# A change to a kernel

A Trainium2 kernel in Tile. Each change is traced through the code before it is run; then its result is given, and at the end why.

## The inputs

The reference program's inputs, by name, type and shape:

~~~text
x: float32 [128, 64, 256]
adj: float32 [64, 64]
L0_gnn_Wg0: float32 [256, 256]
L0_gnn_bg0: float32 [256]
L0_gnn_Wg1: float32 [256, 256]
L0_gnn_bg1: float32 [256]
L0_gnn_Wih: float32 [4, 1024, 256]
L0_gnn_Whh: float32 [4, 1024, 256]
L0_gnn_bih: float32 [4, 1024]
L0_gnn_bhh: float32 [4, 1024]
L1_gnn_W1: float32 [512, 256]
L1_gnn_b1: float32 [512]
L1_gnn_g1: float32 [512]
L1_gnn_be1: float32 [512]
L1_gnn_W2: float32 [256, 512]
L1_gnn_b2: float32 [256]
L1_gnn_g2: float32 [256]
L1_gnn_be2: float32 [256]
L2_gnn_W_lin: float32 [256, 256]
L2_gnn_W_val: float32 [256, 256]
L2_gnn_a: float32 [4, 64]
L2_gnn_W_out: float32 [256, 256]
L2_gnn_src: int32 [512]
L2_gnn_dst: int32 [512]
L3_gnn_W1: float32 [256, 128]
L3_gnn_b1: float32 [128]
L3_gnn_W2: float32 [128, 256]
L3_gnn_b2: float32 [256]
~~~

## The kernel

This version passes the check below. Parts that the changes do not touch are left out, as marked.

~~~python
from contextlib import ExitStack
import concourse.bass as bass
import concourse.tile as tile
from concourse import mybir
from concourse._compat import with_exitstack
F32 = mybir.dt.float32
I32 = mybir.dt.int32
AF = mybir.ActivationFunctionType
ALU = mybir.AluOpType
AX = mybir.AxisListType
PSUM = bass.MemoryType.PSUM
N = 64
NB = 128
D = 256
P = 128
E = 512
NT = NB * N // P
EPS = 2.0 ** -24
SAFMIN = 2.0 ** -126
BIG = 1.0e4
LEAF = 16
QL_FIRST = 32
QL_CHUNK = 16
QL_ROUNDS = 28
# ... lines 25 to 47 left out
def const_array():
    import numpy as np
    blocks = _const_blocks()
    at, pos = 0, {}
    for k, v in blocks.items():
        pos[k] = (at, v.shape[1])
        at += v.shape[1]
    return np.concatenate(list(blocks.values()), axis=1), pos
CONST_POS = const_array()[1]
CONST_COLS = sum(w for _, w in CONST_POS.values())
def u(ap):
    return ap.bitcast(I32)
class Eigh:
    def __init__(self, tc, keep, tmp, psum, consts, ident, ones):
        self.tc, self.nc = tc, tc.nc
        self.keep, self.tmp, self.psum = keep, tmp, psum
        self.ident, self.ones = ident[:N, :N], ones[:N, :N]
        self.consts = consts
        self.junk = keep.tile([N, N], F32, tag="junk", name="junk")
    def c(self, name):
        at, w = CONST_POS[name]
        return self.consts[:, at : at + w]
    def t(self, tag, w=1, bufs=None):
        return self.tmp.tile([N, w], F32, tag=tag, name=tag, bufs=bufs)
    def ps(self, w=N, rows=N):
        return self.psum.tile([P, 512], F32, tag="eps", name="eps")[:rows, :w]
    def tt(self, o, a, b, op):
        self.nc.vector.tensor_tensor(o, a, b, op)
    def mul(self, o, a, b):
        self.tt(o, a, b, ALU.mult)
    def ts(self, o, a, s1, op0, s2=None, op1=ALU.bypass):
        if s2 is None:
            self.nc.vector.tensor_scalar(o, a, s1, None, op0)
        else:
            self.nc.vector.tensor_scalar(o, a, s1, s2, op0, op1)
    def stt(self, o, a, s, b, op0, op1):
        self.nc.vector.scalar_tensor_tensor(o, a, s, b, op0, op1)
    def dot(self, acc, a, b):
        w = a.free_size()
        self.nc.vector.tensor_tensor_reduce(
            out=self.junk[:, :w], in0=a, in1=b, scale=1.0, scalar=0.0,
            op0=ALU.mult, op1=ALU.add, accum_out=acc,
        )
    def put(self, o, mask, data):
        self.nc.vector.copy_predicated(o, u(mask), data)
    def copy(self, o, a):
        self.nc.vector.tensor_copy(o, a)
    def recip(self, o, a):
        self.nc.vector.reciprocal(o, a)
    def mm(self, o, lhsT, rhs):
        self.nc.tensor.matmul(o, lhsT, rhs, start=True, stop=True)
    def twice_sqrt(self, o, h):
        w = h.free_size()
        s, r = self.t("sq_s", w), self.t("sq_r", w)
        self.nc.scalar.activation(s, h, AF.Sqrt)
        self.recip(r, s)
        if w == 1:
            self.stt(o, h, r, s, ALU.mult, ALU.add)
        else:
            self.mul(r, h, r)
            self.tt(o, r, s, ALU.add)
    def abs(self, o, a):
        self.stt(o, a, -1.0, a, ALU.mult, ALU.max)
    def half_sign(self, o, a):
        self.ts(o, a, 0.0, ALU.is_ge, 0.5, ALU.subtract)
    def rows_of(self, o, col, n):
        dg, ps = self.t("dg", N), self.ps(n)
        self.ts(dg[:, :n], self.c(f"diag{n}"), col, ALU.mult)
        self.mm(ps, self.c(f"same{n}"), dg[:, :n])
        self.copy(o, ps)
    def blocks(self, o, x, n, masks):
        for g in range(N // n):
            self.ts(o[:, g * n : (g + 1) * n], x, masks[:, g : g + 1], ALU.mult)
    def transposed(self, o, x):
        ps = self.ps()
        self.nc.tensor.transpose(ps, x, self.ident)
        self.copy(o, ps)
# ... lines 125 to 165 left out
        last, ps = self.t("x"), self.ps(1)
# ... lines 167 to 173 left out
        self.nc.vector.tensor_reduce(m1, drow, AX.X, ALU.max, apply_absolute_value=True)
# ... lines 175 to 186 left out
        for o, src in ((d16, drow), (e16, e)):
# ... lines 188 to 194 left out
        dr, er = self.t("dr", LEAF), self.t("er", LEAF)
# ... lines 196 to 205 left out
    def ql_first(self, d, e, neg, l):
        L = LEAF
        ad, e2, dd, act = (self.t(k, L) for k in ("ad", "e2", "dd", "act"))
        iota = self.c("iota")[:, :L]
# ... lines 210 to 218 left out
    def ql_step(self, d, e, Z, flip, neg):
        L = LEAF
        iota = self.c("iota")[:, :L]
        T = self.t
# ... lines 223 to 248 left out
        dl, dn, dm, el = (T(k) for k in ("dl", "dn", "dm", "el"))
# ... lines 250 to 316 left out
        a, c, x1, x2, sm, df, rt, r1, r2 = (
            T(k) for k in ("va", "vc", "vx1", "vx2", "vsm", "vdf", "vrt", "vr1", "vr2")
        )
# ... lines 320 to 341 left out
        cc, ct, same, one = (T(k) for k in ("vcc", "vct", "vsame", "vone"))
# ... lines 343 to 387 left out
    def leaf_ql(self, d, e, Z, flip):
        tc, nc = self.tc, self.nc
        neg = self.keep.tile([N, LEAF], F32, tag="neg", name="neg")
        left = self.keep.tile([1, 1], I32, tag="left", name="left")
        def unfinished(at_most):
            l, ps = self.t("l"), self.ps(1, 1)
            self.ql_first(d, e, neg, l)
            self.ts(l, l, 50.0, ALU.is_lt)
            self.mm(ps, self.ones[:, 0:1], l)
            self.nc.vector.tensor_scalar(left, ps, 0.5, float(at_most), ALU.is_gt, ALU.mult)
            return nc.values_load(left[0:1, 0:1], min_val=0, max_val=at_most)
# ... lines 399 to 405 left out
    def merge(self, n, Qbd, dcol, erow, Qout, lam):
        T, nc = self.t, self.nc
        diag, same = self.c(f"diag{n}"), self.c(f"same{n}")
        iota = self.c("iota")[:, :n]
# ... lines 410 to 421 left out
        drow, rank, cmp, eq = T("drow", N)[:, :n], T("rank"), T("cmp", N)[:, :n], T("eq", N)[:, :n]
# ... lines 423 to 432 left out
        ps = self.ps(n)
# ... lines 434 to 436 left out
        QT = T("mQT", N)
        self.transposed(QT, Qbd)
        ps = self.ps(n)
# ... lines 440 to 446 left out
        ps = self.ps(n)
# ... lines 448 to 450 left out
        self.nc.vector.tensor_reduce(m1, ds, AX.X, ALU.max, apply_absolute_value=True)
# ... lines 452 to 517 left out
        dcE, kc, nk = T("dcE", bufs=1), T("kc", bufs=1), T("nk")
# ... lines 519 to 531 left out
        both = T("both", N, bufs=1)[:, :n]
# ... lines 533 to 537 left out
        mid, den, sm, ng = T("mid"), T("den", N)[:, :n], T("smr"), T("ng")
        lo, hw, org = T("lo", bufs=1), T("hw", bufs=1), T("org", bufs=1)
        def below(o, at):
            self.ts(den, dd, at, ALU.subtract)
            self.recip(den, den)
            self.dot(sm, den, zk)
            self.ts(o, sm, rho, ALU.mult, -1.0, ALU.is_lt)
# ... lines 545 to 558 left out
        for _ in range(80):
# ... lines 560 to 569 left out
        DT = T("DT", N)[:, :n]
        self.block_transpose(DT, delta, n)
        num, dn = T("num", N)[:, :n], T("dnm", N)[:, :n]
# ... lines 573 to 607 left out
        S = T("S", N)[:, :n]
# ... lines 609 to 612 left out
        ps = self.ps(n)
        self.mm(ps, bt, S)
        self.copy(Qout, ps)
    def block_transpose(self, o, x, n):
        if n == 32:
            self.nc.vector.transpose(o, x)
        else:
            self.transposed(o, x)
    def run(self, A, U, UT):
        k = self.keep
        QT = k.tile([N, 2, N], F32, tag="QT", name="QT")
        e = k.tile([N, N], F32, tag="e", name="e")
        dcol = k.tile([N, 1], F32, tag="dcol", name="dcol")
        d16 = k.tile([N, LEAF], F32, tag="d16", name="d16")
        e16 = k.tile([N, LEAF], F32, tag="e16", name="e16")
        Z = k.tile([N, LEAF], F32, tag="Z", name="Z")
        flip = k.tile([N, 1], F32, tag="flip", name="flip")
# ... lines 630 to 633 left out
        bd = k.tile([N, N], F32, tag="qbd", name="qbd")
        Q32 = k.tile([N, 32], F32, tag="q32", name="q32")
        Q64 = k.tile([N, 2, N], F32, tag="q64", name="q64")
        lam = k.tile([N, 1], F32, tag="lam", name="lam")
        lam2 = k.tile([N, 1], F32, tag="lam2", name="lam2")
# ... lines 639 to 649 left out
def inv_sqrt(nc, pool, o, h):
    s = pool.tile(list(h.shape), F32, tag="is_s", name="is_s")
    r = pool.tile(list(h.shape), F32, tag="is_r", name="is_r")
    nc.scalar.activation(s, h, AF.Sqrt)
    nc.vector.reciprocal(r, s)
    nc.vector.tensor_tensor(r, r, h, ALU.mult)
    nc.vector.tensor_tensor(r, r, s, ALU.add)
    nc.vector.reciprocal(r, r)
    nc.vector.tensor_scalar(o, r, 2.0, None, ALU.mult)
class Norm:
    def __init__(self, nc, pool, X, n):
        self.nc, self.pool, self.X, self.n = nc, pool, X, n
        self.todo = []
    def add(self, t, src):
        nc = self.nc
        if not self.todo:
            self.mv = self.pool.tile([P, self.n, 2], F32, tag="ln_mv", name="ln_mv")
        st = self.pool.tile([P, 6], F32, tag="ln_st", name="ln_st")
        nc.vector.tensor_tensor(self.X[:, t, :], src, self.X[:, t, :], ALU.add)
        nc.vector.bn_stats(st, self.X[:, t, :])
        nc.vector.bn_aggr(self.mv[:, len(self.todo), :], st)
        self.todo.append(t)
        if len(self.todo) == self.n:
            self.flush()
    def flush(self):
        nc, n = self.nc, len(self.todo)
        v = self.pool.tile([P, self.n], F32, tag="ln_v", name="ln_v")
        rs = self.pool.tile([P, self.n], F32, tag="ln_rs", name="ln_rs")
        nc.vector.tensor_scalar(v[:, :n], self.mv[:, :n, 1], 1e-5, None, ALU.add)
        inv_sqrt(nc, self.pool, rs[:, :n], v[:, :n])
        for k, t in enumerate(self.todo):
            x = self.X[:, t, :]
            nc.vector.tensor_scalar(x, x, self.mv[:, k, 0:1], rs[:, k : k + 1], ALU.subtract, ALU.mult)
        self.todo = []
@with_exitstack
def tile_adj_resnorm(ctx: ExitStack, tc: tile.TileContext, I: dict, out: bass.AP, layers: int = 4):
    nc = tc.nc
    v, s, te = nc.vector, nc.scalar, nc.tensor
    const = ctx.enter_context(tc.tile_pool(name="const", bufs=1))
    def load(name, shape, src, eng=nc.sync, dtype=F32):
        t = const.tile(shape, dtype, tag=name, name=name)
        eng.dma_start(t, src)
        return t
    ident = load("ident", [P, P], I["ident"])
    cst = load("cst", [N, CONST_COLS], I["consts"])
    bda = const.tile([P, P], F32, tag="bda", name="bda")
    v.memset(bda, 0.0)
    for b in range(2):
        nc.sync.dma_start(bda[b * N : (b + 1) * N, b * N : (b + 1) * N], I["adjT"])
    X = const.tile([P, NT, D], F32, tag="X", name="X")
    xt = I["x"].rearrange("(t b) n d -> (b n) t d", b=2)
    for g in range(8):
        (nc.sync if g % 2 else nc.gpsimd).dma_start(X[:, 8 * g : 8 * g + 8, :], xt[:, 8 * g : 8 * g + 8, :])
    adj = load("adj", [N, N], I["adj"], s)
    kio = lambda w: w.rearrange("(k p) f -> p k f", p=P)
    wg0 = load("wg0", [P, 2, D], kio(I["Wg0"]), s)
    wg1 = load("wg1", [P, 2, D], kio(I["Wg1"]), s)
    bg0 = load("bg0", [1, D], I["bg0"], s)
    bg1 = load("bg1", [1, D], I["bg1"], s)
    ones = const.tile([P, P], F32, tag="ones", name="ones")
    v.memset(ones, 1.0)
    bdah = const.tile([P, P], F32, tag="bdah", name="bdah")
    bdu = const.tile([P, P], F32, tag="bdu", name="bdu")
    bdut = const.tile([P, P], F32, tag="bdut", name="bdut")
    rsrow = const.tile([1, 4, P], F32, tag="rsrow", name="rsrow")
    with tc.tile_pool(name="ek", bufs=1) as ek, tc.tile_pool(name="et", bufs=2) as et, tc.tile_pool(
        name="eps", bufs=6, space=PSUM
    ) as eps:
        def col(tag):
            return ek.tile([P, 1], F32, tag=tag, name=tag)
        def psum(rows, w):
            return eps.tile([P, 512], F32, tag="eps", name="eps")[:rows, :w]
        cs_, deg, dg, jk = col("cs_"), col("deg"), col("dg"), ek.tile([P, P], F32, tag="jk", name="jk")
        v.tensor_reduce(cs_, bda, AX.X, ALU.add)
        ps = psum(P, 1)
        te.matmul(ps, bda, ones[:, 0:1], start=True, stop=True)
        v.tensor_tensor(deg, ps, cs_, ALU.add)
        v.tensor_tensor(jk, bda, ident, ALU.mult)
        v.tensor_reduce(dg, jk, AX.X, ALU.add)
        v.tensor_tensor(deg, deg, dg, ALU.subtract)
        ps = psum(1, P)
        te.matmul(ps, ones[:, 0:1], bda, start=True, stop=True)
        for k in range(4):
            v.tensor_copy(rsrow[:, k, :], ps)
        deg1, dinv, dv = col("deg1"), col("dinv"), ek.tile([P, P], F32, tag="dv_", name="dv_")
        v.tensor_scalar(deg1, deg, 1.0, None, ALU.add)
        inv_sqrt(nc, et, dinv, deg1)
        v.tensor_scalar(dv, ident, dinv, None, ALU.mult)
        ps = psum(P, P)
        te.matmul(ps, ones, dv, start=True, stop=True)
        v.tensor_tensor(jk, bda, ident, ALU.add)
        v.scalar_tensor_tensor(bdah, jk, dinv, ps, ALU.mult, ALU.mult)
        dpos, A = col("dpos"), ek.tile([N, N], F32, tag="A", name="A")
        v.tensor_scalar(dpos, deg, 0.0, None, ALU.is_gt)
        v.tensor_scalar(deg1, deg, 1e-30, None, ALU.max)
        inv_sqrt(nc, et, dinv, deg1)
        v.tensor_tensor(dinv, dinv, dpos, ALU.mult)
        v.tensor_scalar(dv, ident, dinv, None, ALU.mult)
        dr = psum(N, N)
        te.matmul(dr, ones[:N, :N], dv[:N, :N], start=True, stop=True)
        ps = psum(N, N)
        te.transpose(ps, adj, ident[:N, :N])
        v.tensor_tensor(A, adj, ps, ALU.add)
        v.tensor_scalar(jk[:N, :N], ident[:N, :N], deg[:N], None, ALU.mult)
        v.scalar_tensor_tensor(A, A, -0.5, jk[:N, :N], ALU.mult, ALU.add)
        v.scalar_tensor_tensor(A, A, dinv[:N], dr, ALU.mult, ALU.mult)
        U = ek.tile([P, N], F32, tag="U", name="U")
        UT = ek.tile([P, N], F32, tag="UT", name="UT")
        if layers > 3:
            Eigh(tc, ek, et, eps, cst, ident, ones).run(A, U, UT)
            for bd, m in ((bdu, U), (bdut, UT)):
                v.memset(bd, 0.0)
                for b in range(2):
                    r = slice(b * N, (b + 1) * N)
                    v.tensor_copy(bd[r, r], m[r, :])
    with tc.tile_pool(name="lw", bufs=1) as lw, tc.tile_pool(name="l0", bufs=1) as l0, tc.tile_pool(
        name="l0s", bufs=2
    ) as sm, tc.tile_pool(name="l0p", bufs=8, space=PSUM) as pp:
        G = 4 * D
        wih = lw.tile([P, 4, 2, G], F32, tag="wih", name="wih")
        whh = lw.tile([P, 3, 2, G], F32, tag="whh", name="whh")
        for p in range(4):
            nc.sync.dma_start(wih[:, p], kio(I["WihT"][p]))
            if p:
                nc.gpsimd.dma_start(whh[:, p - 1], kio(I["WhhT"][p]))
        bl = lw.tile([P, 4, 8], F32, tag="bl", name="bl")
        bh = lw.tile([P, 4, 8], F32, tag="bh", name="bh")
# ... lines 777 to 779 left out
        TG, BG = 8, 16
        W = TG * P
        ln = Norm(nc, sm, X, TG)
        for g in range(NT // TG):
            axT = l0.tile([P, 2, W], F32, tag="ay", name="axT")
            for k in range(2):
                for q in range(2):
                    ps = pp.tile([P, 512], F32, tag="ps", name="ps")
                    for j in range(4):
                        te.matmul(ps[:, j * P : (j + 1) * P], X[:, g * TG + q * 4 + j, k * P : (k + 1) * P],
                                  bda, start=True, stop=True)
                    v.tensor_copy(axT[:, k, q * 512 : (q + 1) * 512], ps)
            h1 = l0.tile([P, 2, W], F32, tag="h1", name="h1")
            for c in range(2):
                for q in range(2):
                    ps = pp.tile([P, 512], F32, tag="ps", name="ps")
                    for k in range(2):
                        te.matmul(ps, wg0[:, k, c * P : (c + 1) * P], axT[:, k, q * 512 : (q + 1) * 512],
                                  start=(k == 0), stop=False)
                    te.matmul(ps, bg0[:, c * P : (c + 1) * P], rsrow.rearrange("o a b -> o (a b)"),
                              start=False, stop=True)
                    s.activation(h1[:, c, q * 512 : (q + 1) * 512], ps, AF.Relu)
            y2 = l0.tile([P, TG, D], F32, tag="ay", name="y2")
            for j in range(TG):
                ps = pp.tile([P, 512], F32, tag="ps", name="ps")[:, :D]
# ... lines 805 to 808 left out
            H = l0.tile([P, 2, W], F32, tag="H", name="H", bufs=2)
            for c in range(2):
                for q in range(2):
                    ps = pp.tile([P, 512], F32, tag="ps", name="ps")
# ... lines 813 to 817 left out
            for p in range(1, 5):
                nw = N // p
                nb = 8 if p == 1 else BG
                for b0 in range(0, BG, nb):
                    M = nb * nw
                    def at(c, k):
                        return Hb[:, c, b0 : b0 + nb, k : k + (nw - 1) * p + 1 : p]
                    cst_ = l0.tile([P, 2, 512], F32, tag="lc", name="lc", bufs=2)
                    hst = None
                    for k in range(p):
                        gates = {}
                        for gt in (0, 1, 3, 2):
                            if gt == 1 and k == 0:
                                continue
                            gates[gt] = l0.tile([P, 2, 512], F32, tag="gate", name="gate", bufs=6)
                            for c in range(2):
                                o = gt * 2 + c
                                ps = pp.tile([P, 512], F32, tag="ps", name="ps")[:, :M]
# ... lines 836 to 853 left out
                        if k < p - 1:
                            hst = l0.tile([P, 2, 512], F32, tag="lh", name="lh", bufs=2)
                            v.tensor_tensor(hst[:, :, :M], go, gg, ALU.mult)
                        else:
                            for c in range(2):
                                bw = lambda a: a[:, c, :].rearrange("p (b w) -> p b w", b=nb)
                                v.tensor_tensor(at(c, k), bw(go), bw(gg), ALU.mult)
            for j in range(TG):
                ps = pp.tile([P, 512], F32, tag="ps", name="ps")[:, :D]
                for c in range(2):
                    te.transpose(ps[:, c * P : (c + 1) * P], H[:, c, j * P : (j + 1) * P], ident)
                ln.add(g * TG + j, ps)
    def finish():
        nc.sync.dma_start(out.rearrange("(t b) n d -> (b n) t d", b=2), X)
    if layers == 1:
        return finish()
    with tc.tile_pool(name="l1w", bufs=1) as lw, tc.tile_pool(name="l1s", bufs=2) as sm, tc.tile_pool(
        name="l1p", bufs=6, space=PSUM
    ) as pp:
        def lload(name, shape, src, eng=nc.sync):
            t = lw.tile(shape, F32, tag=name, name=name)
            eng.dma_start(t, src)
            return t
        w1 = lload("w1", [P, 2, 512], kio(I["W1T"]))
        w2 = lload("w2", [P, 4, D], kio(I["W2T"]))
        vec1 = lload("vec1", [P, 3, 4], I["vec1"], s)
        vec2 = lload("vec2", [P, 3, 2], I["vec2"], s)
        NQ = NT // 4
        AT = lw.tile([P, 2, NT * P], F32, tag="AT", name="AT")
        st1 = lw.tile([P, 4, NQ, 6], F32, tag="st1", name="st1")
        st2 = lw.tile([P, 2, NQ, 6], F32, tag="st2", name="st2")
        def first(c, q):
            ps = pp.tile([P, 512], F32, tag="ps", name="ps")
            for k in range(2):
                te.matmul(ps, w1[:, k, c * P : (c + 1) * P], AT[:, k, q * 512 : (q + 1) * 512],
                          start=(k == 0), stop=(k == 1))
            return ps
        def affine(tag, st, vec, n):
            mv = sm.tile([P, n, 2], F32, tag=tag + "mv", name=tag + "mv")
            for c in range(n):
                v.bn_aggr(mv[:, c, :], st[:, c].rearrange("p q k -> p (q k)"))
            sc = lw.tile([P, n], F32, tag=tag + "sc", name=tag + "sc")
            sh = lw.tile([P, n], F32, tag=tag + "sh", name=tag + "sh")
            t = sm.tile([P, n], F32, tag=tag + "t", name=tag + "t")
            v.tensor_scalar(t, mv[:, :, 1], 1e-5, None, ALU.add)
            inv_sqrt(nc, sm, sc, t)
            v.tensor_tensor(sc, sc, vec[:, 1, :], ALU.mult)
            v.tensor_tensor(t, mv[:, :, 0], vec[:, 0, :], ALU.add)
            v.tensor_tensor(t, vec[:, 0, :], t, ALU.subtract)
            v.tensor_tensor(t, t, sc, ALU.mult)
            v.tensor_tensor(sh, t, vec[:, 2, :], ALU.add)
            return sc, sh
        for q in range(NQ):
            for k in range(2):
                ps = pp.tile([P, 512], F32, tag="ps", name="ps")
                for j in range(4):
                    te.matmul(ps[:, j * P : (j + 1) * P], X[:, q * 4 + j, k * P : (k + 1) * P], bdah,
                              start=True, stop=True)
                s.copy(AT[:, k, q * 512 : (q + 1) * 512], ps)
            for c in range(4):
                v.bn_stats(st1[:, c, q, :], first(c, q))
        sc1, sh1 = affine("n1", st1, vec1, 4)
        for q in range(NQ):
            h = sm.tile([P, 4, 512], F32, tag="h", name="h")
            for c in range(4):
                s.activation(h[:, c, :], first(c, q), AF.Relu, bias=sh1[:, c : c + 1], scale=sc1[:, c : c + 1])
            for c in range(2):
                ps = pp.tile([P, 512], F32, tag="ps", name="ps")
# ... lines 922 to 925 left out
        sc2, sh2 = affine("n2", st2, vec2, 2)
        ln = Norm(nc, sm, X, 8)
        for q in range(NQ):
            y = sm.tile([P, 2, 512], F32, tag="y", name="y")
            for c in range(2):
                s.activation(y[:, c, :], AT[:, c, q * 512 : (q + 1) * 512], AF.Identity,
                             bias=sh2[:, c : c + 1], scale=sc2[:, c : c + 1])
            for j in range(4):
                ps = pp.tile([P, 512], F32, tag="ps", name="ps")[:, :D]
                for c in range(2):
                    te.transpose(ps[:, c * P : (c + 1) * P], y[:, c, j * P : (j + 1) * P], ident)
                ln.add(q * 4 + j, ps)
    if layers == 2:
        return finish()
    with tc.tile_pool(name="l2w", bufs=1) as lw, tc.tile_pool(name="l2s", bufs=2) as sm, tc.tile_pool(
        name="l2p", bufs=2, space=PSUM
    ) as pp:
        pmod = lw.tile([P, 1], F32, tag="pmod", name="pmod")
        s.dma_start(pmod, I["pmod"])
        heads = lw.tile([P, P], F32, tag="heads", name="heads")
        s.dma_start(heads, I["heads"])
        acol = lw.tile([P, 2], F32, tag="acol", name="acol")
        s.dma_start(acol, I["acol"])
        wqv = lw.tile([P, 2, 2 * D], F32, tag="wqv", name="wqv")
        nc.sync.dma_start(wqv, kio(I["WqvT"]))
        wo = lw.tile([P, 2, D], F32, tag="wo", name="wo")
        nc.sync.dma_start(wo, kio(I["WoT"]))
        ei = lw.tile([P, 2, E], I32, tag="ei", name="ei")
        for k, name in enumerate(("src", "dst")):
            nc.gpsimd.dma_start(ei[:, k, :], I[name].partition_broadcast(P))
        ef = lw.tile([P, 2, E], F32, tag="ef", name="ef")
        v.tensor_copy(ef, ei)
        OS = lw.tile([P, E], F32, tag="OS", name="OS")
        OD = lw.tile([P, E], F32, tag="OD", name="OD")
        v.tensor_scalar(OS, ef[:, 0, :], pmod, None, ALU.is_equal)
        v.tensor_scalar(OD, ef[:, 1, :], pmod, None, ALU.is_equal)
        GG = lw.tile([P, E], F32, tag="GG", name="GG")
        v.tensor_tensor(GG, OS, OD, ALU.add)
        de = lw.tile([P, 4], I32, tag="de", name="de")
        nc.gpsimd.dma_start(de, I["dcols"])
        def_ = lw.tile([P, 4], F32, tag="def", name="def")
        v.tensor_copy(def_, de)
        iot = lw.tile([P, N], F32, tag="iot", name="iot")
        nc.gpsimd.dma_start(iot, I["iota"])
        ED = lw.tile([P, 4, N], F32, tag="ED", name="ED")
        for k in range(4):
            v.tensor_scalar(ED[:, k, :], iot, def_[:, k : k + 1], None, ALU.is_equal)
        ps = pp.tile([P, 512], F32, tag="s", name="s", bufs=1)
        te.matmul(ps[:N, :], adj, OS[:N, :], start=True, stop=True)
        pick = lw.tile([N, E], F32, tag="pick", name="pick")
        v.tensor_tensor(pick, ps[:N, :], OD[:N, :], ALU.mult)
        ps = pp.tile([P, 512], F32, tag="s", name="s", bufs=1)
        te.matmul(ps, ones[:N, :], pick, start=True, stop=True)
        mk = lw.tile([P, E], F32, tag="mk", name="mk")
        lg = lw.tile([P, E], F32, tag="lg", name="lg")
        v.tensor_scalar(mk, ps, 1e-8, None, ALU.add)
        s.activation(lg, mk, AF.Ln)
        v.tensor_tensor(lg, lg, OS, ALU.mult)
        v.tensor_scalar(mk, OS, 1.0, 1e30, ALU.subtract, ALU.mult)
        v.tensor_tensor(mk, mk, lg, ALU.add)
        ab = lw.tile([P, 2, P], F32, tag="ab", name="ab")
        for c in range(2):
            v.tensor_scalar(ab[:, c, :], heads, acol[:, c : c + 1], None, ALU.mult)
        ln = Norm(nc, sm, X, 4)
        for t in range(NT):
            ps = pp.tile([P, 512], F32, tag="m", name="m", bufs=3)
            for c in range(2):
                te.transpose(ps[:, c * P : (c + 1) * P], X[:, t, c * P : (c + 1) * P], ident)
            xT = sm.tile([P, 2, P], F32, tag="xT", name="xT")
            v.tensor_copy(xT.rearrange("p c n -> p (c n)"), ps[:, :D])
            ps = pp.tile([P, 512], F32, tag="m", name="m", bufs=3)
            for c in range(2):
                te.matmul(ps, xT[:, c, :], wqv[:, c, :], start=(c == 0), stop=(c == 1))
            xqv = sm.tile([P, 512], F32, tag="xqv", name="xqv")
            s.copy(xqv, ps)
            yT = sm.tile([P, 2, P], F32, tag="yT", name="yT")
            for b in range(2):
                r = slice(b * N, (b + 1) * N)
                pm = pp.tile([P, 512], F32, tag="m", name="m", bufs=3)
                for c in range(2):
                    pl = pp.tile([P, 512], F32, tag="l", name="l", bufs=2)
                    te.matmul(pl, xqv[r, c * P : (c + 1) * P], GG[r, :], start=True, stop=True)
                    xs = sm.tile([P, E], F32, tag="xs", name="xs", bufs=3)
                    s.copy(xs, pl)
                    v.scalar_tensor_tensor(xs, pl, 0.2, xs, ALU.mult, ALU.max)
                    pss = pp.tile([P, 512], F32, tag="s", name="s", bufs=1)
                    te.matmul(pss, ab[:, c, :], xs, start=True, stop=True)
                    sc = sm.tile([P, E], F32, tag="sc", name="sc", bufs=3)
                    mx, dn = (sm.tile([P, 1], F32, tag=k, name=k, bufs=4) for k in ("mx", "dn"))
                    v.tensor_tensor_reduce(out=sc, in0=pss, in1=mk, scale=1.0, scalar=-3e38,
                                           op0=ALU.add, op1=ALU.max, accum_out=mx)
                    v.tensor_scalar(mx, mx, -1e29, -1.0, ALU.max, ALU.mult)
                    s.activation(sc, sc, AF.Exp, bias=mx, accum_out=dn)
                    v.tensor_scalar(dn, dn, 1e-30, None, ALU.max)
                    v.reciprocal(dn, dn)
                    dr = sm.tile([P, P], F32, tag="dr", name="dr", bufs=3)
                    v.tensor_scalar(dr, ident, dn, None, ALU.mult)
                    pt = pp.tile([P, 512], F32, tag="t", name="t", bufs=2)
                    for k in range(4):
                        te.matmul(pt[:, k * P : (k + 1) * P], sc[:, k * P : (k + 1) * P], dr, start=True, stop=True)
                    at = sm.tile([P, 512], F32, tag="at", name="at", bufs=3)
                    (v.tensor_copy if c else s.copy)(at, pt)
                    for k in range(4):
                        te.matmul(pm[r, c * P : (c + 1) * P], ED[:, k, :], at[:, k * P : (k + 1) * P],
                                  start=(k == 0), stop=(k == 3))
                mt = sm.tile([P, D], F32, tag="mt", name="mt")
                v.tensor_copy(mt[r, :], pm[r, :D])
                py = pp.tile([P, 512], F32, tag="m", name="m", bufs=3)
                for h in range(4):
                    te.matmul(py[(h % 2) * N : (h % 2 + 1) * N, (h // 2) * N : (h // 2 + 1) * N],
                              xqv[r, D + h * N : D + (h + 1) * N], mt[r, h * N : (h + 1) * N], start=True, stop=True)
                v.tensor_copy(yT[:, :, r], py[:, :P].rearrange("p (c n) -> p c n", c=2))
            po = pp.tile([P, 512], F32, tag="m", name="m", bufs=3)[:, :D]
            for c in range(2):
                te.matmul(po, yT[:, c, :], wo[:, c, :], start=(c == 0), stop=(c == 1))
            ln.add(t, po)
    if layers == 3:
        return finish()
    with tc.tile_pool(name="l3w", bufs=1) as lw, tc.tile_pool(name="l3s", bufs=2) as sm, tc.tile_pool(
        name="l3p", bufs=8, space=PSUM
    ) as pp:
        w1 = lw.tile([P, 2, P], F32, tag="w31", name="w31")
        nc.sync.dma_start(w1, kio(I["W31"]))
        w2 = lw.tile([P, D], F32, tag="w32", name="w32")
        nc.sync.dma_start(w2, I["W32"])
        b1 = lw.tile([P, 1], F32, tag="b31", name="b31")
        s.dma_start(b1, I["b31"])
        b2 = lw.tile([1, D], F32, tag="b32", name="b32")
        s.dma_start(b2, I["b32"])
        ln = Norm(nc, sm, X, 4)
        ov = out.rearrange("(t b) n d -> (b n) t d", b=2)
        for q in range(NT // 4):
            ag = sm.tile([P, 2, 512], F32, tag="ag", name="ag")
            for k in range(2):
                ps = pp.tile([P, 512], F32, tag="ps", name="ps")
                for j in range(4):
                    te.matmul(ps[:, j * P : (j + 1) * P], X[:, q * 4 + j, k * P : (k + 1) * P], bdu,
                              start=True, stop=True)
                v.tensor_copy(ag[:, k, :], ps)
            ps = pp.tile([P, 512], F32, tag="ps", name="ps")
            for k in range(2):
                te.matmul(ps, w1[:, k, :], ag[:, k, :], start=(k == 0), stop=(k == 1))
            h = sm.tile([P, 512], F32, tag="h3", name="h3")
            s.activation(h, ps, AF.Relu, bias=b1)
            for j in range(4):
                ps = pp.tile([P, 512], F32, tag="ps", name="ps")[:, :D]
                te.matmul(ps, h[:, j * P : (j + 1) * P], w2, start=True, stop=False)
                te.matmul(ps, ones[0:1, :], b2, start=False, stop=True)
                y = sm.tile([P, D], F32, tag="y3", name="y3")
                s.copy(y, ps)
                ps = pp.tile([P, 512], F32, tag="ps", name="ps")[:, :D]
                te.matmul(ps, bdut, y, start=True, stop=True)
                ln.add(q * 4 + j, ps)
            nc.sync.dma_start(ov[:, q * 4 : q * 4 + 4, :], X[:, q * 4 : q * 4 + 4, :])
def host_arrays(i):
    import numpy as np
    L0, L1, L2, L3 = ("L0_gnn_", "L1_gnn_", "L2_gnn_", "L3_gnn_")
    i = {k: np.asarray(a) for k, a in i.items()}
    cols = lambda a: a.reshape(-1, P).T
    swap = lambda a: a.transpose(0, 2, 1)
    pp = np.arange(P)
    a = {
        "x": i["x"],
        "adj": i["adj"],
        "adjT": i["adj"].T,
        "Wg0": i[L0 + "Wg0"],
        "Wg1": i[L0 + "Wg1"],
# ... lines 1093 to 1101 left out
        "vec2": np.stack([cols(i[L1 + k]) for k in ("b2", "g2", "be2")], 1),
        "WqvT": np.concatenate([i[L2 + "W_lin"].T, i[L2 + "W_val"].T], 1),
        "WoT": i[L2 + "W_out"].T,
        "acol": cols(i[L2 + "a"]),
        "src": i[L2 + "src"],
        "dst": i[L2 + "dst"],
        "dcols": cols(i[L2 + "dst"]),
        "W31": i[L3 + "W1"],
        "W32": i[L3 + "W2"],
        "b31": i[L3 + "b1"][:, None],
        "b32": i[L3 + "b2"][None],
        "consts": const_array()[0],
        "ident": np.eye(P, dtype=np.float32),
        "pmod": (pp % N).astype(np.float32)[:, None],
        "iota": np.broadcast_to(np.arange(N, dtype=np.float32), (P, N)),
        "heads": (pp[:, None] // N == pp[None, :] // N).astype(np.float32),
    }
    return {k: np.ascontiguousarray(x) for k, x in a.items()}
def kernel(**inputs):
    import concourse.bacc as _bacc
    from concourse.bass_utils import run_bass_kernel_spmd as _run
    nc = _bacc.Bacc("TRN2", target_bir_lowering=False, num_devices=1)
    arrays = {f"in_{k}_dram": a for k, a in host_arrays(inputs).items()}
    aps = {
        k[3:-5]: nc.dram_tensor(k, a.shape, mybir.dt.from_np(a.dtype), kind="ExternalInput").ap()
        for k, a in arrays.items()
    }
    out = nc.dram_tensor("out_0_dram", (NB, N, D), F32, kind="ExternalOutput").ap()
# ... lines 1130 to 1134 left out
~~~

## The check

Each version is built for the chip and then run in the instruction-level simulator with its race detector on. The run must end, and the outputs must be finite and agree with the reference within bounds. A version can fail by a data race, a semaphore race, a deadlock, NaN or inf, wrong values, a read of memory that it has not written, or a refusal by the build. The simulator fills memory that was never written with NaN and refuses most reads of bytes that still belong to an earlier tile. Tile gives a tile its slot at its first write; tiles of one tag take their slots in the order in which the code first writes them, while other ready work may be reordered; a deadlock over slots is found when the kernel is built.

## Change 1, to the kernel above

~~~diff
--- before.py
+++ after.py
@@ -708,6 +708,81 @@
     bg1 = load("bg1", [1, D], I["bg1"], s)
     ones = const.tile([P, P], F32, tag="ones", name="ones")
     v.memset(ones, 1.0)
+    EDGE = (("GG", E), ("lg", E), ("kp", E + 1), ("br", E + 1), ("ES", 4 * N), ("ED", 4 * N))
+    WE = sum(w for _, w in EDGE)
+    dram = ctx.enter_context(tc.tile_pool(name="dram", bufs=1, space=bass.MemoryType.DRAM))
+    edge_d = dram.tile([P, WE], F32, tag="edge_d", name="edge_d")
+    def edge_tables(t):
+        at, o = 0, {}
+        for name, w in EDGE:
+            o[name] = t[:, at : at + w]
+            at += w
+        return [o[k] for k in ("GG", "lg", "kp", "br")] + [o[k].rearrange("p (k n) -> p k n", n=N) for k in ("ES", "ED")]
+    with tc.tile_pool(name="gk", bufs=1) as gk, tc.tile_pool(name="gp", bufs=2, space=PSUM) as gp:
+        def gt_(tag, shape, dtype=F32, bufs=None):
+            return gk.tile(shape, dtype, tag=tag, name=tag, bufs=bufs)
+        edge_s = gt_("edge_s", [P, WE])
+        GG, lg, kp, br, ES, ED = edge_tables(edge_s)
+        pmod = gt_("pmod", [P, 1])
+        s.dma_start(pmod, I["pmod"])
+        iot = gt_("iot", [P, N])
+        nc.gpsimd.dma_start(iot, I["iota"])
+        ei, ef = gt_("ei", [P, 2, E], I32), gt_("ef", [P, 2, E])
+        for k, name in enumerate(("src", "dst")):
+            nc.gpsimd.dma_start(ei[:, k, :], I[name].partition_broadcast(P))
+        v.tensor_copy(ef, ei)
+        ec, ecf = gt_("ec", [P, 2, 4], I32), gt_("ecf", [P, 2, 4])
+        for k, name in enumerate(("src", "dst")):
+            nc.gpsimd.dma_start(ec[:, k, :], I[name].rearrange("(k p) -> p k", p=P))
+        v.tensor_copy(ecf, ec)
+        it, itf = gt_("it", [P, E], I32), gt_("itf", [P, E])
+        nc.gpsimd.iota(it, pattern=[[1, E]], base=0, channel_multiplier=0)
+        v.tensor_copy(itf, it)
+        ic, icf = gt_("ic", [P, 4], I32), gt_("icf", [P, 4])
+        nc.gpsimd.iota(ic, pattern=[[P, 4]], base=0, channel_multiplier=1)
+        v.tensor_copy(icf, ic)
+        kr, kc, cmp, rank = gt_("kr", [P, E]), gt_("kc", [P, 4]), gt_("cmp_", [P, E]), gt_("rank_", [P, 4])
+        v.scalar_tensor_tensor(kr, ef[:, 0, :], float(E), itf, ALU.mult, ALU.add)
+        v.scalar_tensor_tensor(kc, ecf[:, 0, :], float(E), icf, ALU.mult, ALU.add)
+        PM = gt_("PM", [P, 4, E])
+        for k in range(4):
+            v.tensor_scalar(cmp, kr, kc[:, k : k + 1], None, ALU.is_lt)
+            v.tensor_reduce(rank[:, k : k + 1], cmp, AX.X, ALU.add)
+            v.tensor_scalar(PM[:, k, :], itf, rank[:, k : k + 1], None, ALU.is_equal)
+        row = [gt_(f"row{w}", [P, E]) for w in range(2)]
+        for w in range(2):
+            ps = gp.tile([P, 512], F32, tag="gp", name="gp")
+            for k in range(4):
+                lb = gt_("lb", [P, P], bufs=2)
+                v.tensor_scalar(lb, ones, ecf[:, w, k : k + 1], None, ALU.mult)
+                te.matmul(ps, lb, PM[:, k, :], start=(k == 0), stop=(k == 3))
+            v.tensor_copy(row[w], ps)
+        sc_ = gt_("sc_", [P, 4, 2])
+        ps = gp.tile([P, 512], F32, tag="gp", name="gp")
+        for j in range(4):
+            for k in range(4):
+                te.matmul(ps[:, 2 * j : 2 * j + 2], PM[:, k, j * P : (j + 1) * P], ecf[:, :, k],
+                          start=(k == 0), stop=(k == 3))
+        v.tensor_copy(sc_.rearrange("p k w -> p (k w)"), ps[:, :8])
+        for k in range(4):
+            for w, o in enumerate((ES, ED)):
+                v.tensor_scalar(o[:, k, :], iot, sc_[:, k, w : w + 1], None, ALU.is_equal)
+        v.memset(kp, 0.0)
+        v.tensor_tensor(kp[:, 1:E], row[0][:, 1:], row[0][:, : E - 1], ALU.is_equal)
+        v.tensor_scalar(br, kp, 1.0, 1e30, ALU.subtract, ALU.mult)
+        OS, OD = gt_("OS", [P, E]), gt_("OD", [P, E])
+        v.tensor_scalar(OS, row[0], pmod, None, ALU.is_equal)
+        v.tensor_scalar(OD, row[1], pmod, None, ALU.is_equal)
+        v.tensor_tensor(GG, OS, OD, ALU.add)
+        ps = gp.tile([P, 512], F32, tag="gp", name="gp")
+        te.matmul(ps[:N, :], adj, OS[:N, :], start=True, stop=True)
+        pick = gt_("pick", [N, E])
+        v.tensor_tensor(pick, ps[:N, :], OD[:N, :], ALU.mult)
+        ps = gp.tile([P, 512], F32, tag="gp", name="gp")
+        te.matmul(ps, ones[:N, :], pick, start=True, stop=True)
+        v.tensor_scalar(cmp, ps, 1e-8, None, ALU.add)
+        s.activation(lg, cmp, AF.Ln)
+        nc.sync.dma_start(edge_d, edge_s)
     bdah = const.tile([P, P], F32, tag="bdah", name="bdah")
     bdu = const.tile([P, P], F32, tag="bdu", name="bdu")
     bdut = const.tile([P, P], F32, tag="bdut", name="bdut")
@@ -937,108 +1012,141 @@
                 ln.add(q * 4 + j, ps)
     if layers == 2:
         return finish()
+    HB = NB // 2
+    HT = NT // 2
     with tc.tile_pool(name="l2w", bufs=1) as lw, tc.tile_pool(name="l2s", bufs=2) as sm, tc.tile_pool(
-        name="l2p", bufs=2, space=PSUM
-    ) as pp:
-        pmod = lw.tile([P, 1], F32, tag="pmod", name="pmod")
-        s.dma_start(pmod, I["pmod"])
+        name="l2p", bufs=3, space=PSUM
+    ) as pp, tc.tile_pool(name="l2g", bufs=3, space=PSUM) as pg, tc.tile_pool(name="l2c", bufs=2, space=PSUM) as pc:
+        edge_s = lw.tile([P, WE], F32, tag="edge_s", name="edge_s")
+        nc.sync.dma_start(edge_s, edge_d)
+        GG, lg, kp, br, ES, ED = edge_tables(edge_s)
         heads = lw.tile([P, P], F32, tag="heads", name="heads")
         s.dma_start(heads, I["heads"])
         acol = lw.tile([P, 2], F32, tag="acol", name="acol")
         s.dma_start(acol, I["acol"])
-        wqv = lw.tile([P, 2, 2 * D], F32, tag="wqv", name="wqv")
-        nc.sync.dma_start(wqv, kio(I["WqvT"]))
+        wq = lw.tile([P, 2, D + 4], F32, tag="wq", name="wq")
+        wv = lw.tile([P, 2, D], F32, tag="wv", name="wv")
+        nc.sync.dma_start(wq[:, :, :D], kio(I["WqvT"])[:, :, :D])
+        nc.sync.dma_start(wv, kio(I["WqvT"])[:, :, D:])
         wo = lw.tile([P, 2, D], F32, tag="wo", name="wo")
         nc.sync.dma_start(wo, kio(I["WoT"]))
-        ei = lw.tile([P, 2, E], I32, tag="ei", name="ei")
-        for k, name in enumerate(("src", "dst")):
-            nc.gpsimd.dma_start(ei[:, k, :], I[name].partition_broadcast(P))
-        ef = lw.tile([P, 2, E], F32, tag="ef", name="ef")
-        v.tensor_copy(ef, ei)
-        OS = lw.tile([P, E], F32, tag="OS", name="OS")
-        OD = lw.tile([P, E], F32, tag="OD", name="OD")
-        v.tensor_scalar(OS, ef[:, 0, :], pmod, None, ALU.is_equal)
-        v.tensor_scalar(OD, ef[:, 1, :], pmod, None, ALU.is_equal)
-        GG = lw.tile([P, E], F32, tag="GG", name="GG")
-        v.tensor_tensor(GG, OS, OD, ALU.add)
-        de = lw.tile([P, 4], I32, tag="de", name="de")
-        nc.gpsimd.dma_start(de, I["dcols"])
-        def_ = lw.tile([P, 4], F32, tag="def", name="def")
-        v.tensor_copy(def_, de)
-        iot = lw.tile([P, N], F32, tag="iot", name="iot")
-        nc.gpsimd.dma_start(iot, I["iota"])
-        ED = lw.tile([P, 4, N], F32, tag="ED", name="ED")
-        for k in range(4):
-            v.tensor_scalar(ED[:, k, :], iot, def_[:, k : k + 1], None, ALU.is_equal)
-        ps = pp.tile([P, 512], F32, tag="s", name="s", bufs=1)
-        te.matmul(ps[:N, :], adj, OS[:N, :], start=True, stop=True)
-        pick = lw.tile([N, E], F32, tag="pick", name="pick")
-        v.tensor_tensor(pick, ps[:N, :], OD[:N, :], ALU.mult)
-        ps = pp.tile([P, 512], F32, tag="s", name="s", bufs=1)
-        te.matmul(ps, ones[:N, :], pick, start=True, stop=True)
-        mk = lw.tile([P, E], F32, tag="mk", name="mk")
-        lg = lw.tile([P, E], F32, tag="lg", name="lg")
-        v.tensor_scalar(mk, ps, 1e-8, None, ALU.add)
-        s.activation(lg, mk, AF.Ln)
-        v.tensor_tensor(lg, lg, OS, ALU.mult)
-        v.tensor_scalar(mk, OS, 1.0, 1e30, ALU.subtract, ALU.mult)
-        v.tensor_tensor(mk, mk, lg, ALU.add)
-        ab = lw.tile([P, 2, P], F32, tag="ab", name="ab")
+        ah = lw.tile([P, 2, 2], F32, tag="ah", name="ah")
         for c in range(2):
-            v.tensor_scalar(ab[:, c, :], heads, acol[:, c : c + 1], None, ALU.mult)
+            for h in range(2):
+                v.tensor_scalar(ah[:, c, h : h + 1], heads[:, h * N : h * N + 1], acol[:, c : c + 1], 0.2,
+                                ALU.mult, ALU.mult)
+        ps = pp.tile([P, 512], F32, tag="m", name="m")
+        for k in range(2):
+            for c in range(2):
+                te.transpose(ps[:, (k * 2 + c) * P : (k * 2 + c + 1) * P], wq[:, k, c * P : (c + 1) * P], ident)
+        wqt = lw.tile([P, 512], F32, tag="wqt", name="wqt")
+        v.tensor_copy(wqt, ps)
+        ps = pp.tile([P, 512], F32, tag="m", name="m")
+        for k in range(2):
+            for c in range(2):
+                te.matmul(ps[:, k * 4 + c * 2 : k * 4 + c * 2 + 2], wqt[:, (k * 2 + c) * P : (k * 2 + c + 1) * P],
+                          ah[:, c, :], start=True, stop=True)
+        for k in range(2):
+            v.tensor_copy(wq[:, k, D:], ps[:, k * 4 : k * 4 + 4])
+        az = lw.tile([P, 2, 3 * N], F32, tag="az", name="az")
+        v.memset(az, 0.0)
+        for c in range(2):
+            for h in range(2):
+                v.tensor_scalar(az[:, c, (h + 1) * N - 1 : (h + 1) * N], ah[:, c, h : h + 1], 4.0, None, ALU.mult)
+        QB = [lw.tile([P, 2, 2, HB], F32, tag=f"QB{k}", name=f"QB{k}") for k in range(2)]
+        for q in QB:
+            v.memset(q, 0.0)
+        M2 = lw.tile([P, 4, HT, N], F32, tag="M2", name="M2")
         ln = Norm(nc, sm, X, 4)
-        for t in range(NT):
-            ps = pp.tile([P, 512], F32, tag="m", name="m", bufs=3)
+        kf, kb, bf, bb = kp[:, :E], kp[:, 1:], br[:, :E], br[:, 1:]
+        def scores(half):
+            xv = []
+            sc = [pc.tile([P, 512], F32, tag="sc", name="sc") for _ in range(2)]
+            for tt in range(HT):
+                t = half * HT + tt
+                ps = pp.tile([P, 512], F32, tag="m", name="m")
+                for c in range(2):
+                    te.transpose(ps[:, c * P : (c + 1) * P], X[:, t, c * P : (c + 1) * P], ident)
+                xT = sm.tile([P, 2, P], F32, tag="xT", name="xT")
+                v.tensor_copy(xT.rearrange("p c n -> p (c n)"), ps[:, :D])
+                pq = pp.tile([P, 512], F32, tag="m", name="m")[:, : D + 4]
+                pv = pp.tile([P, 512], F32, tag="m", name="m")[:, :D]
+                for c in range(2):
+                    te.matmul(pq, xT[:, c, :], wq[:, c, :], start=(c == 0), stop=(c == 1))
+                    te.matmul(pv, xT[:, c, :], wv[:, c, :], start=(c == 0), stop=(c == 1))
+                xq = sm.tile([P, D + 4], F32, tag="xq", name="xq", bufs=3)
+                s.copy(xq, pq)
+                xv.append(sm.tile([P, D], F32, tag="xv", name="xv", bufs=HT + 8))
+                v.tensor_copy(xv[-1], pv)
+                for b in range(2):
+                    r = slice(b * N, (b + 1) * N)
+                    v.tensor_copy(QB[half][r, :, :, 2 * tt + b], xq[r, D:].rearrange("p (c h) -> p c h", c=2))
+                for c in range(2):
+                    pl = [pg.tile([P, 512], F32, tag="l", name="l") for _ in range(2)]
+                    for b in range(2):
+                        r = slice(b * N, (b + 1) * N)
+                        te.matmul(pl[b], xq[r, c * P : (c + 1) * P], GG[r, :], start=True, stop=True)
+                    for b in range(2):
+                        hb = 2 * tt + b
+                        xs = sm.tile([P, E], F32, tag="xs", name="xs", bufs=4)
+                        if b == 0 or tt % 4:
+                            s.activation(xs, pl[b], AF.Relu)
+                        else:
+                            v.tensor_scalar(xs, pl[b], 0.0, None, ALU.max)
+                        te.matmul(sc[c], az[:, c, N - 1 - hb : 3 * N - 1 - hb], xs, start=(hb == 0), stop=False)
             for c in range(2):
-                te.transpose(ps[:, c * P : (c + 1) * P], X[:, t, c * P : (c + 1) * P], ident)
-            xT = sm.tile([P, 2, P], F32, tag="xT", name="xT")
-            v.tensor_copy(xT.rearrange("p c n -> p (c n)"), ps[:, :D])
-            ps = pp.tile([P, 512], F32, tag="m", name="m", bufs=3)
+                te.matmul(sc[c], QB[half][:, c].rearrange("p h b -> p (h b)"), GG, start=False, stop=True)
+            return sc, xv
+        def softmax(sc):
+            at = sm.tile([P, 4, 2, 2, HB], F32, tag="at", name="at", bufs=1)
             for c in range(2):
-                te.matmul(ps, xT[:, c, :], wqv[:, c, :], start=(c == 0), stop=(c == 1))
-            xqv = sm.tile([P, 512], F32, tag="xqv", name="xqv")
-            s.copy(xqv, ps)
-            yT = sm.tile([P, 2, P], F32, tag="yT", name="yT")
-            for b in range(2):
-                r = slice(b * N, (b + 1) * N)
-                pm = pp.tile([P, 512], F32, tag="m", name="m", bufs=3)
+                e = sm.tile([P, E], F32, tag="se", name="se")
+                f = sm.tile([P, E], F32, tag="sf", name="sf")
+                v.tensor_tensor(e, sc[c], lg, ALU.add)
+                v.tensor_tensor_scan(f, bf, e, -1e30, ALU.add, ALU.max)
+                v.tensor_tensor_scan(f[:, ::-1], bb[:, ::-1], f[:, ::-1], -1e30, ALU.add, ALU.max)
+                v.tensor_tensor(e, e, f, ALU.subtract)
+                s.activation(e, e, AF.Exp)
+                v.tensor_tensor_scan(f, kf, e, 0.0, ALU.mult, ALU.add)
+                v.tensor_tensor_scan(f[:, ::-1], kb[:, ::-1], f[:, ::-1], 0.0, ALU.mult, ALU.max)
+                v.reciprocal(f, f)
+                v.tensor_tensor(e, e, f, ALU.mult)
+                ps = pg.tile([P, 512], F32, tag="l", name="l")
+                for k in range(4):
+                    te.transpose(ps[:, k * P : (k + 1) * P], e[:, k * P : (k + 1) * P], ident)
+                s.copy(at[:, :, c], ps.rearrange("p (k h b) -> p k h b", k=4, h=2))
+            return at
+        def weights(at):
+            av = at.rearrange("p k c h (t b) -> p k (c h) t b", b=2)
+            for s0 in range(0, N, 4):
+                ps = pg.tile([P, 512], F32, tag="l", name="l")
+                for i in range(4):
+                    so = sm.tile([P, 4, N], F32, tag="so", name="so", bufs=4)
+                    nc.gpsimd.tensor_tensor(so, ED, ES[:, :, s0 + i : s0 + i + 1].to_broadcast([P, 4, N]), ALU.mult)
+                    for k in range(4):
+                        for b in range(2):
+                            te.matmul(ps[b * N : (b + 1) * N, i * P : (i + 1) * P], so[:, k, :], av[:, k, :, :, b],
+                                      start=(k == 0), stop=(k == 3))
+                v.tensor_copy(M2[:, :, :, s0 : s0 + 4], ps.rearrange("p (i h t) -> p h t i", i=4, h=4))
+        def values(half, xv):
+            for tt in range(HT):
+                py = pp.tile([P, 512], F32, tag="m", name="m")
+                for b in range(2):
+                    r = slice(b * N, (b + 1) * N)
+                    for h in range(4):
+                        o = (h // 2) * P + b * N
+                        te.matmul(py[(h % 2) * N : (h % 2 + 1) * N, o : o + N],
+                                  xv[tt][r, h * N : (h + 1) * N], M2[r, h, tt, :], start=True, stop=True)
+                yT = sm.tile([P, 2, P], F32, tag="yT", name="yT")
+                s.copy(yT.rearrange("p c n -> p (c n)"), py[:, :D])
+                po = pp.tile([P, 512], F32, tag="m", name="m")[:, :D]
                 for c in range(2):
-                    pl = pp.tile([P, 512], F32, tag="l", name="l", bufs=2)
-                    te.matmul(pl, xqv[r, c * P : (c + 1) * P], GG[r, :], start=True, stop=True)
-                    xs = sm.tile([P, E], F32, tag="xs", name="xs", bufs=3)
-                    s.copy(xs, pl)
-                    v.scalar_tensor_tensor(xs, pl, 0.2, xs, ALU.mult, ALU.max)
-                    pss = pp.tile([P, 512], F32, tag="s", name="s", bufs=1)
-                    te.matmul(pss, ab[:, c, :], xs, start=True, stop=True)
-                    sc = sm.tile([P, E], F32, tag="sc", name="sc", bufs=3)
-                    mx, dn = (sm.tile([P, 1], F32, tag=k, name=k, bufs=4) for k in ("mx", "dn"))
-                    v.tensor_tensor_reduce(out=sc, in0=pss, in1=mk, scale=1.0, scalar=-3e38,
-                                           op0=ALU.add, op1=ALU.max, accum_out=mx)
-                    v.tensor_scalar(mx, mx, -1e29, -1.0, ALU.max, ALU.mult)
-                    s.activation(sc, sc, AF.Exp, bias=mx, accum_out=dn)
-                    v.tensor_scalar(dn, dn, 1e-30, None, ALU.max)
-                    v.reciprocal(dn, dn)
-                    dr = sm.tile([P, P], F32, tag="dr", name="dr", bufs=3)
-                    v.tensor_scalar(dr, ident, dn, None, ALU.mult)
-                    pt = pp.tile([P, 512], F32, tag="t", name="t", bufs=2)
-                    for k in range(4):
-                        te.matmul(pt[:, k * P : (k + 1) * P], sc[:, k * P : (k + 1) * P], dr, start=True, stop=True)
-                    at = sm.tile([P, 512], F32, tag="at", name="at", bufs=3)
-                    (v.tensor_copy if c else s.copy)(at, pt)
-                    for k in range(4):
-                        te.matmul(pm[r, c * P : (c + 1) * P], ED[:, k, :], at[:, k * P : (k + 1) * P],
-                                  start=(k == 0), stop=(k == 3))
-                mt = sm.tile([P, D], F32, tag="mt", name="mt")
-                v.tensor_copy(mt[r, :], pm[r, :D])
-                py = pp.tile([P, 512], F32, tag="m", name="m", bufs=3)
-                for h in range(4):
-                    te.matmul(py[(h % 2) * N : (h % 2 + 1) * N, (h // 2) * N : (h // 2 + 1) * N],
-                              xqv[r, D + h * N : D + (h + 1) * N], mt[r, h * N : (h + 1) * N], start=True, stop=True)
-                v.tensor_copy(yT[:, :, r], py[:, :P].rearrange("p (c n) -> p c n", c=2))
-            po = pp.tile([P, 512], F32, tag="m", name="m", bufs=3)[:, :D]
-            for c in range(2):
-                te.matmul(po, yT[:, c, :], wo[:, c, :], start=(c == 0), stop=(c == 1))
-            ln.add(t, po)
+                    te.matmul(po, yT[:, c, :], wo[:, c, :], start=(c == 0), stop=(c == 1))
+                ln.add(half * HT + tt, po)
+        for half in range(2):
+            sc, xv = scores(half)
+            weights(softmax(sc))
+            values(half, xv)
     if layers == 3:
         return finish()
     with tc.tile_pool(name="l3w", bufs=1) as lw, tc.tile_pool(name="l3s", bufs=2) as sm, tc.tile_pool(
~~~

### Trace

1. Hunks in order.
- Hunk 1 adds a prologue: DRAM tile `edge_d` [128, 2562] fp32, SBUF pool `gk`, PSUM pool `gp` (2 banks). It ranks edges by `src*512+index`, builds `PM`, `row`, `sc_`, and the tables `GG, lg, kp, br, ES, ED` inside `edge_s`, then stores them.
- Hunk 2, head: pools `l2w`, `l2s`, PSUM `l2p` (3), `l2g` (3), `l2c` (2); new tiles `edge_s, wq, wv, ah, wqt, az, QB, M2`.
- Hunk 2, body: `scores`, `softmax`, `weights`, `values` replace the per-tile loop; tags `xv` (bufs 40), `xq`, `xs`, `at`, `se`, `sf`, `so`, `yT`.
- The code has no hand-written semaphores. The `kernel` tail and part of `host_arrays` are left out.

2. Does pool `gk` fit? Bytes per partition: `edge_s` 10248, `ei`+`ef` 8192, `it`+`itf` 4096, `kr`+`cmp_` 4096, `PM` 8192, `row` 4096, `lb` 1024, `OS`+`OD`+`pick` 6144, small tiles under 1 KiB. That is about 46 KiB. Beside it `const` holds `X` = 64·256·4 = 65536 bytes plus weights. The sum stays far under the limit. `gp` closes before `eps` (6 banks) opens.

3. Does layer 2 fit? The Trainium skill, "SBUF — State Buffer", gives about 208 KiB usable per partition.
- `l2w`: `edge_s` 10248, `heads` 512, `wq` 2080, `wv` 2048, `wo` 2048, `wqt` 2048, `az` 1536, `QB` 2×1024, `M2` 4·32·64·4 = 32768, small about 100. Total about 55.4 KB.
- `l2s`: `xT` 2×1024, `xq` 3×1040, `xv` 40×1024 = 40960, `xs` 4×2048, `at` 4096, `se` 4096, `sf` 4096, `so` 4×1024, `yT` 2048, norm tiles under 1 KB. Total about 73.5 KB.
- `const`: `X` 65536, five further [P,P] tiles plus `ident` 3072, `wg0/1` 4096, `bg0/1` 2048, `rsrow` 2048, `adj` 256, about 77 KB plus `cst`, whose width is left out.
- The sum is about 206,000 bytes against about 208 KiB, leaving about 6.8 KB for `cst`.
- The passing layer 0 gives a bound: `wih` 32768, `whh` 24576, `ay` 8192, `h1` 8192, `H` 16384, `lc` 8192, `gate` 24576, `lh` 8192 = 131,072 bytes. That exceeds the 128.9 KB here, under the same `const`. Space closes. PSUM is 3+3+2 = 8 banks.

4. Are the prologue's accumulation groups safe? The `sc_` matmuls write `ps[:, 2j:2j+2]` with j outer and k inner, so each group ends before the next `start=True`. A start clears bits only, so finished columns keep their data. The copy reads columns 0..7, all written. `edge_s` is fully written: `kp` by `memset`, `br` from all 513 columns, `ES/ED` for k 0..3, `GG`, `lg`. No unwritten bytes reach `edge_d`.

5. Is the `ec` load legal? `I[name].rearrange("(k p) -> p k", p=P)` gives a DRAM source of shape [128,4] whose last dim steps 128 elements. The Trainium skill, "DMA: Bandwidth & Descriptors", says such a pattern lowers to one descriptor per element, here 512, and advises a contiguous last dim. The removed code fed the same data through the host-made `dcols`. Whether the builder accepts the strided form is not shown; it remains a possible refusal.

6. Do slots deadlock? `pq` and `pv` plus the transpose `ps` use the 3 `m` slots, each released by a copy. `pl` takes 2 of 3 `l` slots. `xv` needs 32 live of 40; half 1 reuses slots as `values(0)` reads them, and those reads come earlier in program order. The two `sc` slots are released in `softmax`. `QB[half]` columns 2tt+b cover 0..63 on both row halves.

7. Does the `QB` matmul give the linear term? `lhsT = QB[half][:, c]` is [128, (h b)] and `rhs = GG` spans all 128 partitions. Column (h, hb) holds `xq[r, D+2c+h]` only on rows `r` of parity b; the other rows are 0 from `memset`. The sum is 0.2·a·(q_src+q_dst). `az` holds 0.8·a at columns 63 and 127. For hb=0 the slice is 63:191, placing them at outputs 0 and 64; for hb=63 the slice is 0:128, placing them at 63 and 127. Row h·64+hb matches (h b). Leaky ReLU = 0.2x + 0.8·relu(x) holds. `hb == 0` starts each `sc[c]` on all four quadrants.

8. Do the two `pl[b]` matmuls collide? They come from row tiles 0 and 64 and write separate tiles, hence separate banks.

9. Do the `weights` groups interleave safely? For each i, b=0 writes partitions 0..63 and b=1 writes 64..127. These are different quadrants, so each start clears only its own bits. Both read 128-row operands, one row tile. All 512 columns get written. `M2[(b,n), head, t, s]` holds the weight from source s to destination n, which matches the old `mt`. The GpSimd `tensor_tensor` touches SBUF only.

10. Do the `values` matmuls collide? All eight write one tile `py`, one bank.
- b=0: operands `xv[tt][0:64]`, `M2[0:64]`, row tile 0. h=0 writes partitions 0:64, columns 0:64; h=1 64:128, 0:64; h=2 0:64, 128:192; h=3 64:128, 128:192.
- b=1: operands at partitions 64:128, row tile 64. h=0 writes partitions 0:64, columns 64:128; h=1 64:128, 64:128; h=2 and h=3 columns 192:256.
- Row tile 0 and row tile 64 therefore write the same bank and the same quadrants, back to back. Between them lies only TensorE queue order, and the copy to `yT` follows all eight.
- The Trainium skill, "PSUM — Partial Sum Buffer", states that different row tiles cannot access one bank at the same time, that software must synchronise them, and that such writes into one bank × quadrant raise the collision error.
- The removed code allocated `py` inside the `for b` loop, one PSUM tile per row tile, which separated them. That separation is gone. This is an unordered bank conflict on every trip, first at half 0, tt 0.

11. Softmax, briefly. `br` is −1e30 where `kp` is 0, that is at source changes and at both ends (`bf[0]`, and `br[512]` at the end of `bb`), so segments reset at source changes. The reverse scans run in place with identical input and output patterns. Each segment's maximum contributes exp(0)=1, so `f` ≥ 1 and the reciprocal stays finite.

12. Weighing. Space, slots, written bytes and values close. The strided `ec` load and the reversed scans could be refused at build, but no printed line makes that certain. The row-tile conflict in `py` holds on every schedule. The forecast is a PSUM bank conflict at the first `values` trip.

Verdict before the run: it fails with a data race (chance of passing: 17 in 100).

### Result

The version failed with a data race.

~~~text
PsumBankConflict: PSUM bank conflict (core 0): PE WRITE(m_21151) and the earlier PE WRITE(m_21151) both use PSUM bank 1, partitions 0-31, and nothing orders them: the earlier instruction is PE instruction #4673 and engine PE is only synchronized with PE instructions through #4670. PSUM collision: two Tensor Engine matmuls from different row tiles (stationary operands at SBUF partitions 0 and 64, tiling mode 64x64) write the same PSUM bank quadrant (partitions 0-63 and 0-63) without ordering. The PE array runs different row tiles of one tiling mode concurrently; on trn2 this is NRT error 1004 (PSUM_COLLISION) at 4 or more fp32 columns per matmul and silently wrong sums at 1-2 columns.
Prior Instruction I-21154 :  PE Matmult out=[dt.float32@m_21151_set+128:[[512, 64], [1, 64]]] in=[dt.float32@M2_19255_set+4096:[[8192, 64], [1, 64]], dt.float32@xv_19271_set+128:[[256, 64], [1, 64]]] start_tensor_calc=True stop_tensor_calc=True tile_size=(64, 64) tile_position=(0, 0) 
Current Instruction I-21156 :  PE Matmult out=[dt.float32@m_21151_set+64:[[512, 64], [1, 64]]] in=[dt.float32@M2_19255_set+524288:[[8192, 64], [1, 64]], dt.float32@xv_19271_set+16384:[[256, 64], [1, 64]]] start_tensor_calc=True stop_tensor_calc=True tile_size=(64, 64) tile_position=(64, 0) 
~~~

## Trying a fix

Step 10 found this fault. The message's pair is its h=2 matmul of b=0 (`set+128`, operands at partition 0) and h=0 matmul of b=1 (`set+64`, partition 64), both in `m_21151`, bank 1. The repair gives each row tile its own PSUM tile.

~~~diff
--- before.py
+++ after.py
@@ -1131,13 +1131,13 @@
         def values(half, xv):
             for tt in range(HT):
-                py = pp.tile([P, 512], F32, tag="m", name="m")
+                yT = sm.tile([P, 2, P], F32, tag="yT", name="yT")
                 for b in range(2):
                     r = slice(b * N, (b + 1) * N)
+                    py = pp.tile([P, 512], F32, tag="m", name="m")
                     for h in range(4):
-                        o = (h // 2) * P + b * N
+                        o = (h // 2) * N
                         te.matmul(py[(h % 2) * N : (h % 2 + 1) * N, o : o + N],
                                   xv[tt][r, h * N : (h + 1) * N], M2[r, h, tt, :], start=True, stop=True)
-                yT = sm.tile([P, 2, P], F32, tag="yT", name="yT")
-                s.copy(yT.rearrange("p c n -> p (c n)"), py[:, :D])
+                    s.copy(yT[:, :, r], py[:, :P].rearrange("p (c n) -> p c n", c=2))
                 po = pp.tile([P, 512], F32, tag="m", name="m")[:, :D]
                 for c in range(2):
~~~

Two live `py` tiles occupy different banks, and reuse of a slot waits for its copy. Each trip takes three `m` tiles from three slots, each released by its own reader, so no deadlock is expected. The four blocks of each `py` fill columns 0 to 127, all that the copy reads, and `yT` keeps its layout. No pool grows. The second half, layer 3 and the value comparison were not reached before, so a hidden fault remains possible; a pass is likelier. Chance of passing: 86 in 100.

The patched version passed the check.

The pass confirms that a separate `py` for each value of `b` removes the conflict; the patched version was not run on a chip. The patch cures the fault and keeps the batched scores, softmax and weights. It gives up the single copy into `yT`, and each trip now takes three `m` tiles instead of two. No other printed place needs mending: `scores` already gives each row tile its own `pl`.

## Why change 1 failed

The deciding rule comes from the Trainium skill, "PSUM — Partial Sum Buffer": different row tiles may not access one PSUM bank at the same time, and software must keep them apart; disjoint columns do not. That page reports error 1004 on a chip from four fp32 columns per matmul, and these write 64. Before the change, `py` was allocated inside `for b`, so each tile took matmuls of one row tile.

The trace in hindsight. Step 10 decided it, and it holds. Two details elsewhere are wrong. Step 5 says the removed code fed the same data through `dcols`, which held only `dst`, while `ec` loads `src` as well. The `QB` columns of step 6 cover 0..63 only with the two row halves taken together, even columns on rows 0-63 and odd columns on rows 64-127, as step 7 uses them.

The failing build reached simulation, which settles the doubts about a refusal: the strided `ec` load of step 5, the reversed scans of step 12 and the space of step 3 were all accepted. Step 3 rested on the left-out width of `cst` and closed through the layer-0 bound of 131,072 bytes. The trip given in step 10 is right in tt 0; half 0 is likely, since the message does not name it. The trace named no second fault, and the passing run showed none.

To carry over. When a PSUM tile allocation moves out of a loop whose index selects the operands' start partition, check whether matmuls from different row tiles now write the same bank and quadrant with nothing but queue order between them; disjoint columns do not separate them.
